# A change to a kernel

A Trainium2 kernel in raw Bass. Each change is traced through the code before it is run; then its result is given, and at the end why.

## The inputs

From the reference program:

~~~python
kernel_name = 'mk_cond_resid_d2_seqx_r4_0b37c4'
~~~

The reference program's inputs, by name, type and shape:

~~~text
x: float32 [8, 256, 256]
cond_1024: float32 [8, 256]
L0_cond_weight: float32 [256, 256]
L1_cond_Wxz: float32 [256, 256]
L1_cond_bxz: float32 [256]
L1_cond_Whz: float32 [256, 256]
L1_cond_bhz: float32 [256]
L1_cond_Wxr: float32 [256, 256]
L1_cond_bxr: float32 [256]
L1_cond_Whr: float32 [256, 256]
L1_cond_bhr: float32 [256]
L1_cond_Wxh: float32 [256, 256]
L1_cond_bxh: float32 [256]
L1_cond_Whh: float32 [256, 256]
L1_cond_bhh: float32 [256]
L1_cond_Whq: float32 [256, 256]
L1_cond_bhq: float32 [256]
~~~

## The kernel

This version passes the check below. Lines that stand in the diff are not repeated here, as marked.

~~~python
import concourse.bass as bass
from concourse import mybir
from contextlib import ExitStack
def modulated_linear_then_gru(
    nc: bass.Bass,
    x_cm: bass.AP,
    cond_cm: bass.AP,
    w_mod_cm: bass.AP,
    w_in_cm: bass.AP,
    w_rec_cm: bass.AP,
    w_out_cm: bass.AP,
    gate_bias: bass.AP,
    out_bias: bass.AP,
    out: bass.AP,
):
    fp32 = mybir.dt.float32
    bf16 = mybir.dt.bfloat16
    ALU = mybir.AluOpType
    ACT = mybir.ActivationFunctionType
    P = 128
    KC = x_cm.shape[1]
# ... lines 22 to 31 stand in the diff
    ctx = ExitStack()
# ... lines 33 to 48 stand in the diff
        bias_hi = sb("bias_hi", [96, 3, C], bf16)
        bias_rest = sb("bias_rest", [96, 3, C])
# ... lines 51 to 92 stand in the diff
        x1_ready = sem("x1_ready")
        y_ready = sem("y_ready")
# ... lines 95 to 190 stand in the diff
            def own(ins):
# ... lines 192 to 374 stand in the diff
    import concourse.bacc as bacc
    from concourse.bass_utils import run_bass_kernel_spmd
    def channel_major(a):
        return np.ascontiguousarray(np.asarray(a).T.reshape(-1, 128, a.shape[0]).transpose(1, 0, 2))
    x = np.asarray(inputs["x"])
    nb, nt, nch = x.shape
    w = {g: (inputs[f"L1_cond_Wx{g}"], inputs[f"L1_cond_Wh{g}"]) for g in "rzh"}
    bias = np.zeros((96, 3, nch), x.dtype)
    for i, g in enumerate("rzh"):
        for row in (0, 32, 64):
            bias[row, i] = inputs[f"L1_cond_bx{g}"]
            bias[row + 1, i] = inputs[f"L1_cond_bh{g}"]
    arrays = {
        "x_cm": channel_major(x.transpose(1, 0, 2).reshape(nt * nb, nch)),
        "cond_cm": channel_major(inputs["cond_1024"]),
        "w_mod_cm": channel_major(np.asarray(inputs["L0_cond_weight"]).T),
        "w_in_cm": np.ascontiguousarray(np.stack([channel_major(w[g][0]) for g in "rzh"], 1)),
        "w_rec_cm": np.ascontiguousarray(np.stack([channel_major(w[g][1]) for g in "rzh"], 1)),
        "w_out_cm": channel_major(inputs["L1_cond_Whq"]),
        "gate_bias": bias,
        "out_bias": np.ascontiguousarray(np.asarray(inputs["L1_cond_bhq"]).reshape(-1, 128).T),
# ... lines 396 to 402 stand in the diff
~~~

## The check

Each version is built for the chip and then run in the instruction-level simulator with its race detector on. The run must end, and the outputs must be finite and agree with the reference within bounds. A version can fail by a data race, a semaphore race, a deadlock, NaN or inf, wrong values, a read of memory that it has not written, or a refusal by the build. The simulator fills memory that was never written with NaN and refuses most reads of bytes that still belong to an earlier tile.

## Change 1, to the kernel above

~~~diff
--- before.py
+++ after.py
@@ -22,10 +22,14 @@
     C = P * KC
     B = cond_cm.shape[2]
     T = x_cm.shape[2] // B
-    HALF = 8
-    HC = HALF * B
-    BLOCK = 2 * HALF
-    ITERS = T // BLOCK
+    BLOCK = 16
+    BC = BLOCK * B
+    BODY = 2 * BLOCK
+    ITERS = T // BODY
+    NB = T // BLOCK
+    GROUPS = 4
+    GC = T * B // GROUPS
+    PARTS = 3
     R, Z, G = 0, 1, 2
     EPS = 1e-8
     SCALE = float(C) ** -0.5
@@ -33,16 +37,18 @@
     with ctx:
         def sb(name, shape, dt=fp32):
             return ctx.enter_context(nc.sbuf_tensor(name, shape, dt))
-        def pb(name, shape):
-            return ctx.enter_context(nc.psum_tensor(name, shape, fp32))
+        def pb(name):
+            return ctx.enter_context(nc.psum_tensor(name, [P, 512], fp32))
         def sem(name):
             return ctx.enter_context(nc.semaphore(name))
         x = sb("x", [P, KC, T * B])
-        x1 = sb("x1", [P, KC, T * B])
+        x1 = sb("x1", [P, KC, (1 + NB + 1) * BC])
         cond = sb("cond", [P, KC, B])
         w_mod = sb("w_mod", [P, KC, C])
         w_in = sb("w_in", [P, 3, KC, C])
         w_rec = sb("w_rec", [P, 3, KC, C])
+        w_rest = sb("w_rest", [P, 3, KC, C])
+        w_part = [sb(f"w_part{i}", [P, 3, KC, C], bf16) for i in range(PARTS)]
         w_out = sb("w_out", [P, KC, C])
         bq = sb("bq", [P, KC])
         bias = sb("bias", [96, 3, C])
@@ -51,42 +57,53 @@
         bias_mid = sb("bias_mid", [96, 3, C], bf16)
         bias_rest2 = sb("bias_rest2", [96, 3, C])
         bias_parts = sb("bias_parts", [96, 3, C], bf16)
-        ones = sb("ones", [96, HC], bf16)
+        ones = sb("ones", [96, BC], bf16)
         ys = sb("ys", [P, KC, B])
         ys_sq = sb("ys_sq", [P, KC, B])
         w_mod_sq = sb("w_mod_sq", [P, KC, C])
         d_sq = sb("d_sq", [P, KC, B])
         minus_half = sb("minus_half", [P, KC, B])
         d = sb("d", [P, KC, B])
-        xs = sb("xs", [P, 2, KC, HALF, B])
-        lin = sb("lin", [P, 2, KC, HALF, B])
-        hidden = sb("hidden", [P, KC, BLOCK, B, 2])
+        xs = sb("xs", [P, KC, T, B])
+        lin = sb("lin", [P, KC, T, B])
+        hidden = sb("hidden", [P, KC, BODY, PARTS, B, 2])
+        r_hidden = sb("r_hidden", [P, KC, PARTS, B])
         r_gate = sb("r_gate", [P, KC, B])
+        z_sum = sb("z_sum", [P, KC, B])
+        z_pre = sb("z_pre", [P, KC, B])
         z_gate = sb("z_gate", [P, KC, B])
-        r_hidden = sb("r_hidden", [P, KC, B])
         scan_mul = sb("scan_mul", [P, KC, B, 2])
         scan_add = sb("scan_add", [P, KC, B, 2])
-        result = sb("result", [P, KC, BLOCK * B])
-        chunk_bank = [[pb(f"chunk_bank{p}{k}", [P, 512]) for k in range(KC)] for p in range(2)]
-        z_bank = [pb(f"z_bank{p}", [P, 512]) for p in range(2)]
-        y_bank = pb("y_bank", [P, 512])
-        lin_bank = pb("lin_bank", [P, 512])
+        result = sb("result", [P, 2, KC, BC])
+        hidden_bf = hidden[:, :, :, :, :, :].rearrange("p k s g b two -> p k s (g b two)").bitcast(bf16)
+        r_hidden_bf = r_hidden[:, :, :, :].rearrange("p k g b -> p k (g b)").bitcast(bf16)
+        def h_parts(k, slot, lo, hi):
+            return hidden_bf[:, k, slot, 4 * B * lo + 3:4 * B * hi:4]
+        def rh_parts(k, lo, hi):
+            return r_hidden_bf[:, k, 2 * B * lo + 1:2 * B * hi:2]
+        chunk_bank = [[pb(f"chunk_bank{p}{k}") for k in range(KC)] for p in range(2)]
+        z_bank = [pb(f"z_bank{p}") for p in range(2)]
+        z_rec_bank = pb("z_rec_bank")
+        y_bank = pb("y_bank")
+        lin_bank = [chunk_bank[1], [z_bank[1], y_bank]]
         def pre(parity, gate, m, lo, hi):
             if gate == Z:
-                return z_bank[parity][:, m * HC + lo * B:m * HC + hi * B]
-            at = 0 if gate == R else HC
+                return z_bank[parity][:, m * BC + lo * B:m * BC + hi * B]
+            at = 0 if gate == R else BC
             return chunk_bank[parity][m][:, at + lo * B:at + hi * B]
         ld_cond, ld_wmod, ld_bias, ld_bq = sem("ld_cond"), sem("ld_wmod"), sem("ld_bias"), sem("ld_bq")
-        ld_x = [sem(f"ld_x{i}") for i in range(4)]
+        ld_x = [sem(f"ld_x{i}") for i in range(GROUPS)]
         ld_win, ld_wrec, ld_wout = sem("ld_win"), sem("ld_wrec"), sem("ld_wout")
         dve_step = sem("dve_step")
+        ys_ready = sem("ys_ready")
         wsq_ready = sem("wsq_ready")
         dsq_ready = sem("dsq_ready")
         d_sq_ready = sem("d_sq_ready")
         exponent_ready = sem("exponent_ready")
         d_ready = sem("d_ready")
         bias_ready = sem("bias_ready")
-        ys_ready = sem("ys_ready")
+        part_ready = sem("part_ready")
+        rest_ready = sem("rest_ready")
         xs_ready = sem("xs_ready")
         linp_ready = sem("linp_ready")
         lin_ready = sem("lin_ready")
@@ -95,96 +112,78 @@
         res_ready = sem("res_ready")
         stored = sem("stored")
         pre_r = [sem(f"pre_r{k}") for k in range(KC)]
-        pre_z = sem("pre_z")
+        rec_z = sem("rec_z")
         pre_g = [sem(f"pre_g{k}") for k in range(KC)]
         r_ready = [sem(f"r_ready{k}") for k in range(KC)]
         z_ready = sem("z_ready")
         g_ready = [sem(f"g_ready{k}") for k in range(KC)]
         rh_ready = [sem(f"rh_ready{k}") for k in range(KC)]
+        rh_rest = sem("rh_rest")
+        rh_rest2 = sem("rh_rest2")
+        z_summed = sem("z_summed")
+        pre_z = sem("pre_z")
         gates_ready = sem("gates_ready")
         h_ready = [sem(f"h_ready{k}") for k in range(KC)]
+        h_rest = sem("h_rest")
+        h_rest2 = sem("h_rest2")
         block = ctx.enter_context(nc.Block())
         @block.sync
         def _(sp):
-            quarter = T * B // 4
             sp.dma_start(cond[:, :, :], cond_cm).then_inc(ld_cond, 16)
-            sp.dma_start(x[:, :, 0:quarter], x_cm[:, :, 0:quarter]).then_inc(ld_x[0], 16)
-            sp.dma_start(w_in[:, :, :, :], w_in_cm).then_inc(ld_win, 16)
-            for i in range(1, 4):
-                at = slice(i * quarter, (i + 1) * quarter)
+            sp.dma_start(x[:, :, 0:GC], x_cm[:, :, 0:GC]).then_inc(ld_x[0], 16)
+            sp.dma_start(w_rec[:, :, :, :], w_rec_cm).then_inc(ld_wrec, 16)
+            for i in range(1, GROUPS):
+                at = slice(i * GC, (i + 1) * GC)
                 sp.dma_start(x[:, :, at], x_cm[:, :, at]).then_inc(ld_x[i], 16)
-            sp.wait_ge(res_ready, KC)
-            sp.dma_start(out[:, :, 0:HC], result[:, :, HC:2 * HC]).then_inc(stored, 16)
-            with sp.Fori(1, ITERS) as it:
-                sp.wait_ge(res_ready, it * (2 * KC) + KC)
-                sp.dma_start(out[:, :, bass.ds(it * (2 * HC) - HC, 2 * HC)], result[:, :, :]).then_inc(stored, 16)
-            sp.wait_ge(res_ready, ITERS * 2 * KC)
-            sp.dma_start(out[:, :, T * B - HC:T * B], result[:, :, 0:HC]).then_inc(stored, 16)
-            sp.wait_ge(stored, 16 * (ITERS + 1))
+            sp.dma_start(w_out[:, :, :], w_out_cm).then_inc(ld_wout, 16)
+            def store(n, parity):
+                sp.wait_ge(res_ready, (n + 1) * KC)
+                sp.dma_start(out[:, :, bass.ds(n * BC, BC)], result[:, 1 - parity, :, :]).then_inc(stored, 16)
+            with sp.Fori(0, ITERS) as it:
+                for p in range(2):
+                    store(it * 2 + p, p)
+            store(NB, 0)
+            sp.wait_ge(stored, 16 * (NB + 1))
         @block.gpsimd
         def _(pool):
-            def scale_x(n, parity):
-                cols = bass.ds(n * HC, HC)
-                for k in range(KC):
-                    mul = nc.gpsimd.tensor_tensor(
-                        xs[:, parity, k, :, :], x[:, k, cols].rearrange("p (t b) -> p t b", b=B),
-                        ys[:, k, :].unsqueeze(1).to_broadcast([P, HALF, B]), ALU.mult)
-                mul.then_inc(xs_ready, 1)
-            def add_x(n, parity):
-                cols = bass.ds(n * HC, HC)
-                for k in range(KC):
-                    add = nc.gpsimd.tensor_tensor(
-                        x1[:, k, cols].rearrange("p (t b) -> p t b", b=B), lin[:, parity, k, :, :],
-                        x[:, k, cols].rearrange("p (t b) -> p t b", b=B), ALU.add)
-                add.then_inc(x1_ready, 1)
             nc.gpsimd.memset(minus_half[:, :, :], -0.5).then_inc(exponent_ready, 1)
+            nc.gpsimd.memset(x1[:, :, 0:BC], 0.0)
+            nc.gpsimd.memset(x1[:, :, (1 + NB) * BC:], 0.0).then_inc(x1_ready, 1)
             pool.wait_ge(exponent_ready, 1)
-            pool.wait_ge(ys_ready, 1)
-            pool.wait_ge(ld_x[0], 16)
-            scale_x(0, 0)
-            scale_x(1, 1)
             pool.wait_ge(d_sq_ready, 1)
             nc.gpsimd.tensor_tensor(d[:, :, :], d_sq[:, :, :], minus_half[:, :, :], ALU.pow).then_inc(d_ready, 1)
-            for n in range(2):
-                pool.wait_ge(lin_ready, n + 1)
-                add_x(n, n)
-            pool.wait_ge(linp_ready, 1)
-            scale_x(2, 0)
-            for i in range(1, 4):
-                pool.wait_ge(ld_x[i], 16)
-            def block_steps(it, last):
-                for p in range(2):
-                    n = it * 2 + p
-                    if not (last and p == 1):
-                        pool.wait_ge(linp_ready, n + 2)
-                        scale_x(n + 3, (p + 1) % 2)
-                    pool.wait_ge(lin_ready, n + 3)
-                    add_x(n + 2, p)
-            with pool.Fori(0, ITERS - 2) as it:
-                block_steps(it, False)
-            block_steps(ITERS - 2, True)
+            for i in range(GROUPS):
+                pool.wait_ge(lin_ready, i + 1)
+                for k in range(KC):
+                    add = nc.gpsimd.tensor_tensor(
+                        x1[:, k, BC + i * GC:BC + (i + 1) * GC],
+                        lin[:, k, :, :].rearrange("p t b -> p (t b)")[:, i * GC:(i + 1) * GC],
+                        x[:, k, i * GC:(i + 1) * GC], ALU.add)
+                add.then_inc(x1_ready, 1)
         @block.scalar
         def _(act):
             act.dma_start(w_mod[:, :, :], w_mod_cm).then_inc(ld_wmod, 16)
             act.dma_start(bias[:, :, :], gate_bias).then_inc(ld_bias, 16)
-            act.dma_start(w_rec[:, :, :, :], w_rec_cm).then_inc(ld_wrec, 16)
-            act.dma_start(w_out[:, :, :], w_out_cm).then_inc(ld_wout, 16)
+            act.dma_start(w_in[:, :, :, :], w_in_cm).then_inc(ld_win, 16)
             act.dma_start(bq[:, :], out_bias).then_inc(ld_bq, 16)
-            def step(it, s):
-                t = it * BLOCK + s
-                p, j = s // HALF, s % HALF
-                for k in range(KC):
-                    act.wait_ge(pre_r[k], t + 1)
-                    nc.scalar.activation(r_gate[:, k, :], pre(p, R, k, j, j + 1), ACT.Sigmoid).then_inc(r_ready[k], 1)
-                act.wait_ge(pre_z, t + 1)
-                zp = z_bank[p][:, 0:KC * HC].rearrange("p (k c) -> p k c", k=KC)[:, :, j * B:(j + 1) * B]
-                nc.scalar.activation(z_gate[:, :, :], zp, ACT.Sigmoid).then_inc(z_ready, 1)
-                for k in range(KC):
-                    act.wait_ge(pre_g[k], t + 1)
-                    nc.scalar.activation(scan_add[:, k, :, 0], pre(p, G, k, j, j + 1), ACT.Tanh).then_inc(g_ready[k], 1)
+            act.wait_ge(ld_wrec, 16)
+            nc.scalar.activation(w_part[0][:, :, :, :], w_rec[:, :, :, :], ACT.Copy).then_inc(part_ready, 1)
+            act.wait_ge(rest_ready, 1)
+            nc.scalar.activation(w_part[1][:, :, :, :], w_rest[:, :, :, :], ACT.Copy).then_inc(part_ready, 1)
             with act.Fori(0, ITERS) as it:
-                for s in range(BLOCK):
-                    step(it, s)
+                for s in range(BODY):
+                    t = it * BODY + s
+                    p, j = s // BLOCK, s % BLOCK
+                    for k in range(KC):
+                        act.wait_ge(pre_r[k], t + 1)
+                        nc.scalar.activation(r_gate[:, k, :], pre(p, R, k, j, j + 1),
+                                             ACT.Sigmoid).then_inc(r_ready[k], 1)
+                    act.wait_ge(pre_z, t + 1)
+                    nc.scalar.activation(z_gate[:, :, :], z_pre[:, :, :], ACT.Sigmoid).then_inc(z_ready, 1)
+                    for k in range(KC):
+                        act.wait_ge(pre_g[k], t + 1)
+                        nc.scalar.activation(scan_add[:, k, :, 0], pre(p, G, k, j, j + 1),
+                                             ACT.Tanh).then_inc(g_ready[k], 1)
         @block.vector
         def _(dve):
             done = [0]
@@ -192,183 +191,239 @@
                 done[0] += 1
                 ins.then_inc(dve_step, 1)
                 dve.wait_ge(dve_step, done[0])
+            def h_word(slot, part, k=slice(0, KC)):
+                return hidden[:, k, slot, part, :, 1]
+            def split_h(slot, t1):
+                for k in range(KC):
+                    dve.wait_ge(h_ready[k], t1)
+                nc.vector.tensor_tensor(h_word(slot, 1), h_word(slot, 0), h_high(slot, 0), ALU.subtract
+                                        ).then_inc(h_rest, 1)
+                dve.wait_ge(h_rest, t1)
+                nc.vector.tensor_tensor(h_word(slot, 2), h_word(slot, 1), h_high(slot, 1), ALU.subtract
+                                        ).then_inc(h_rest2, 1)
+            def h_high(slot, part):
+                return hidden_bf[:, :, slot, 4 * B * part + 3:4 * B * (part + 1):4]
             dve.wait_ge(ld_cond, 16)
             own(nc.vector.tensor_scalar(ys[:, :, :], cond[:, :, :], SCALE, None, ALU.mult))
-            nc.vector.tensor_copy(ys[:, :, :], ys[:, :, :]).then_inc(ys_ready, 1)
-            dve.wait_ge(ys_ready, 1)
-            own(nc.vector.tensor_tensor(ys_sq[:, :, :], ys[:, :, :], ys[:, :, :], ALU.mult))
-            for k in range(KC):
-                nc.vector.tensor_copy(hidden[:, k, BLOCK - 1, :, 1], cond[:, k, :]).then_inc(h_ready[k], 1)
+            nc.vector.tensor_tensor(ys_sq[:, :, :], ys[:, :, :], ys[:, :, :], ALU.mult).then_inc(ys_ready, 1)
             dve.wait_ge(ld_wmod, 16)
             nc.vector.tensor_tensor(w_mod_sq[:, :, :], w_mod[:, :, :], w_mod[:, :, :], ALU.mult).then_inc(wsq_ready, 1)
+            def scale_x(i):
+                dve.wait_ge(ld_x[i], 16)
+                steps = slice(i * T // GROUPS, (i + 1) * T // GROUPS)
+                for k in range(KC):
+                    mul = nc.vector.tensor_tensor(
+                        xs[:, k, steps, :], x[:, k, i * GC:(i + 1) * GC].rearrange("p (t b) -> p t b", b=B),
+                        ys[:, k, :].unsqueeze(1).to_broadcast([P, T // GROUPS, B]), ALU.mult)
+                mul.then_inc(xs_ready, 1)
+            def modulate(i):
+                dve.wait_ge(linp_ready, i + 1)
+                steps = slice(i * T // GROUPS, (i + 1) * T // GROUPS)
+                for k in range(KC):
+                    mul = nc.vector.tensor_tensor(
+                        lin[:, k, steps, :], lin_bank[i % 2][k][:, :].rearrange("p (t b) -> p t b", b=B),
+                        d[:, k, :].unsqueeze(1).to_broadcast([P, T // GROUPS, B]), ALU.mult)
+                mul.then_inc(lin_ready, 1)
+            scale_x(0)
+            own(nc.vector.memset(hidden[:, :, :, :, :, :], 0.0))
+            for k in range(KC):
+                nc.vector.tensor_copy(h_word(BODY - 1, 0, k), cond[:, k, :]).then_inc(h_ready[k], 1)
+            dve.wait_ge(dsq_ready, 1)
+            nc.vector.tensor_scalar(d_sq[:, :, :], z_rec_bank[:, 0:KC * B].rearrange("p (k b) -> p k b", k=KC),
+                                    EPS, None, ALU.add).then_inc(d_sq_ready, 1)
+            split_h(BODY - 1, 1)
             nc.vector.memset(scan_mul[:, :, :, :], 0.0)
             own(nc.vector.memset(ones[:, :], 1.0))
-            dve.wait_ge(dsq_ready, 1)
-            sums = lin_bank[:, 0:KC * B].rearrange("p (k b) -> p k b", k=KC)
-            nc.vector.tensor_scalar(d_sq[:, :, :], sums, EPS, None, ALU.add).then_inc(d_sq_ready, 1)
-            dve.wait_ge(ld_bias, 16)
-            own(nc.vector.tensor_copy(bias_hi[:, :, :], bias[:, :, :]))
-            own(nc.vector.tensor_tensor(bias_rest[:, :, :], bias[:, :, :], bias_hi[:, :, :], ALU.subtract))
-            own(nc.vector.tensor_copy(bias_mid[:, :, :], bias_rest[:, :, :]))
-            own(nc.vector.tensor_tensor(bias_rest2[:, :, :], bias_rest[:, :, :], bias_mid[:, :, :], ALU.subtract))
-            nc.vector.tensor_copy(bias_parts[0:32, :, :], bias_hi[0:32, :, :])
-            nc.vector.tensor_copy(bias_parts[32:64, :, :], bias_mid[32:64, :, :])
-            nc.vector.tensor_copy(bias_parts[64:96, :, :], bias_rest2[64:96, :, :]).then_inc(bias_ready, 1)
-            def modulate(n, parity):
-                prod = lin_bank[:, 0:KC * HC].rearrange("p (k t b) -> p k t b", k=KC, b=B)
-                dve.wait_ge(linp_ready, n + 1)
-                for k in range(KC):
-                    mul = nc.vector.tensor_tensor(
-                        lin[:, parity, k, :, :], prod[:, k, :, :],
-                        d[:, k, :].unsqueeze(1).to_broadcast([P, HALF, B]), ALU.mult)
-                mul.then_inc(lin_ready, 1)
+            for i in range(1, GROUPS):
+                scale_x(i)
+                if i == 1:
+                    dve.wait_ge(d_ready, 1)
+                modulate(i - 1)
+                if i == 1:
+                    dve.wait_ge(ld_bias, 16)
+                    own(nc.vector.tensor_copy(bias_hi[:, :, :], bias[:, :, :]))
+                    own(nc.vector.tensor_tensor(bias_rest[:, :, :], bias[:, :, :], bias_hi[:, :, :], ALU.subtract))
+                    own(nc.vector.tensor_copy(bias_mid[:, :, :], bias_rest[:, :, :]))
+                    own(nc.vector.tensor_tensor(bias_rest2[:, :, :], bias_rest[:, :, :], bias_mid[:, :, :],
+                                                ALU.subtract))
+                    nc.vector.tensor_copy(bias_parts[0:32, :, :], bias_hi[0:32, :, :])
+                    nc.vector.tensor_copy(bias_parts[32:64, :, :], bias_mid[32:64, :, :])
+                    nc.vector.tensor_copy(bias_parts[64:96, :, :], bias_rest2[64:96, :, :]).then_inc(bias_ready, 1)
+                if i == 2:
+                    dve.wait_ge(part_ready, 1)
+                    nc.vector.tensor_tensor(w_rest[:, :, :, :], w_rec[:, :, :, :], w_part[0][:, :, :, :],
+                                            ALU.subtract).then_inc(rest_ready, 1)
+            modulate(GROUPS - 1)
+            dve.wait_ge(part_ready, 2)
+            nc.vector.tensor_tensor(w_part[2][:, :, :, :], w_rest[:, :, :, :], w_part[1][:, :, :, :],
+                                    ALU.subtract).then_inc(rest_ready, 1)
+            dve.wait_ge(ld_bq, 16)
             def finish(n, parity, k):
-                at = HC * (1 - parity)
                 nc.vector.scalar_tensor_tensor(
-                    out=result[:, k, at:at + HC], in0=y_bank[:, k * HC:(k + 1) * HC], scalar=bq[:, k:k + 1],
-                    in1=x1[:, k, bass.ds(n * HC, HC)], op0=ALU.add, op1=ALU.add).then_inc(res_ready, 1)
-            dve.wait_ge(d_ready, 1)
-            for n in range(2):
-                modulate(n, n)
-            dve.wait_ge(ld_bq, 16)
-            def block_steps(it, first, last):
-                for s in range(BLOCK):
-                    t = it * BLOCK + s
-                    p, j = s // HALF, s % HALF
+                    out=result[:, 1 - parity, k, :], in0=y_bank[:, k * BC:(k + 1) * BC], scalar=bq[:, k:k + 1],
+                    in1=x1[:, k, bass.ds(n * BC, BC)], op0=ALU.add, op1=ALU.add).then_inc(res_ready, 1)
+            with dve.Fori(0, ITERS) as it:
+                for s in range(BODY):
+                    t = it * BODY + s
+                    p, j = s // BLOCK, s % BLOCK
                     n = it * 2 + p
-                    before = (s - 1) % BLOCK
+                    before = (s - 1) % BODY
                     for k in range(KC):
-                        dve.wait_ge(h_ready[k], t + 1)
                         dve.wait_ge(r_ready[k], t + 1)
-                        nc.vector.tensor_tensor(r_hidden[:, k, :], r_gate[:, k, :], hidden[:, k, before, :, 1],
+                        nc.vector.tensor_tensor(r_hidden[:, k, 0, :], r_gate[:, k, :], h_word(before, 0, k),
                                                 ALU.mult).then_inc(rh_ready[k], 1)
-                    if j == 3 and not (last):
-                        modulate(n + 2, p)
-                    if j in (4, 5) and not (first and p == 0):
-                        if j == 4:
-                            dve.wait_ge(y_ready, n)
-                            if p == 0:
-                                dve.wait_ge(stored, it * 16)
-                            elif first:
-                                pass
-                        finish(n - 1, 1 - p, j - 4)
+                    dve.wait_ge(rh_ready[1], t + 1)
+                    nc.vector.tensor_tensor(r_hidden[:, :, 1, :], r_hidden[:, :, 0, :],
+                                            r_hidden_bf[:, :, 1:2 * B:2], ALU.subtract).then_inc(rh_rest, 1)
+                    dve.wait_ge(rh_rest, t + 1)
+                    nc.vector.tensor_tensor(r_hidden[:, :, 2, :], r_hidden[:, :, 1, :],
+                                            r_hidden_bf[:, :, 2 * B + 1:4 * B:2], ALU.subtract).then_inc(rh_rest2, 1)
+                    dve.wait_ge(rec_z, t + 1)
+                    nc.vector.tensor_reduce(
+                        z_sum[:, :, :],
+                        z_rec_bank[:, 0:KC * PARTS * B].rearrange("p (m g b) -> p m b g", m=KC, g=PARTS),
+                        axis=mybir.AxisListType.X, op=ALU.add).then_inc(z_summed, 1)
+                    dve.wait_ge(z_summed, t + 1)
+                    nc.vector.tensor_tensor(
+                        z_pre[:, :, :], z_sum[:, :, :],
+                        z_bank[p][:, 0:KC * BC].rearrange("p (m c) -> p m c", m=KC)[:, :, j * B:(j + 1) * B],
+                        ALU.add).then_inc(pre_z, 1)
+                    if j in (8, 9):
+                        if j == 8:
+                            dve.wait_ge(y_ready, n + 1)
+                        finish(n, p, j - 8)
                     dve.wait_ge(z_ready, t + 1)
-                    nc.vector.tensor_tensor(scan_add[:, :, :, 1], z_gate[:, :, :], hidden[:, :, before, :, 1],
-                                            ALU.mult).then_inc(gates_ready, 1)
+                    nc.vector.tensor_tensor(scan_add[:, :, :, 1], z_gate[:, :, :], h_word(before, 0),
+                                            ALU.mult)
                     nc.vector.tensor_scalar(scan_mul[:, :, :, 1], z_gate[:, :, :], -1.0, 1.0, ALU.mult,
                                             ALU.add).then_inc(gates_ready, 1)
-                    dve.wait_ge(gates_ready, 2 * t + 2)
+                    dve.wait_ge(gates_ready, t + 1)
                     for k in range(KC):
                         dve.wait_ge(g_ready[k], t + 1)
                         nc.vector.tensor_tensor_scan(
-                            hidden[:, k, s, :, :].rearrange("p b two -> p (b two)"),
+                            hidden[:, k, s, 0, :, :].rearrange("p b two -> p (b two)"),
                             scan_mul[:, k, :, :].rearrange("p b two -> p (b two)"),
                             scan_add[:, k, :, :].rearrange("p b two -> p (b two)"),
                             0.0, ALU.mult, ALU.add).then_inc(h_ready[k], 1)
-            block_steps(0, True, False)
-            with dve.Fori(1, ITERS - 1) as it:
-                block_steps(it, False, False)
-            block_steps(ITERS - 1, False, True)
-            dve.wait_ge(y_ready, 2 * ITERS)
-            dve.wait_ge(stored, ITERS * 16)
+                    split_h(s, t + 2)
+            dve.wait_ge(y_ready, NB + 1)
             for k in range(KC):
-                finish(2 * ITERS - 1, 1, k)
+                finish(NB, 0, k)
         @block.tensor
         def _(pe):
-            def product(bank_cols, w, m, moving, first, last=True):
-                for k in range(KC):
-                    mm = nc.tensor.matmul(bank_cols, w[:, k, m * P:(m + 1) * P], moving(k),
+            def product(cols, w, m, moving, first):
+                for k in range(KC):
+                    mm = nc.tensor.matmul(cols, w[:, k, m * P:(m + 1) * P], moving(k),
                                           start=(first and k == 0), stop=True, skip_group_check=True)
                 return mm
-            def mod_product(parity, m):
-                return product(lin_bank[:, m * HC:(m + 1) * HC], w_mod, m,
-                               lambda k: xs[:, parity, k, :, :].rearrange("p t b -> p (t b)"), m == 0)
-            def in_product(n, parity, gate, m):
-                cols = pre(parity, gate, m, 0, HALF)
-                first = (gate == R) or (gate == Z and m == 0)
-                product(cols, w_in[:, gate, :, :], m, lambda k: x1[:, k, bass.ds(n * HC, HC)], first)
-                return nc.tensor.matmul(cols, bias_parts[:, gate, m * P:(m + 1) * P], ones[:, :],
-                                        start=False, stop=True, skip_group_check=True)
-            def out_product(parity, m):
-                return product(y_bank[:, m * HC:(m + 1) * HC], w_out, m,
-                               lambda k: hidden[:, k, parity * HALF:(parity + 1) * HALF, :, 1]
-                               .rearrange("p t b -> p (t b)"), m == 0)
-            def rec_tile(parity, gate, m, k, j, moving):
-                return nc.tensor.matmul(pre(parity, gate, m, j, j + 1), w_rec[:, gate, k, m * P:(m + 1) * P], moving,
-                                        start=False, stop=True, skip_group_check=True)
+            def in_tile(n, parity, gate, m, k):
+                first = k == 0 and (gate == R or (gate == Z and m == 0))
+                return nc.tensor.matmul(pre(parity, gate, m, 0, BLOCK), w_in[:, gate, k, m * P:(m + 1) * P],
+                                        x1[:, k, bass.ds((n + 1) * BC, BC)],
+                                        start=first, stop=True, skip_group_check=True)
+            def in_bias(parity, gate, m):
+                return nc.tensor.matmul(pre(parity, gate, m, 0, BLOCK), bias_parts[:, gate, m * P:(m + 1) * P],
+                                        ones[:, :], start=False, stop=True, skip_group_check=True)
+            def out_tile(parity, m, k):
+                return nc.tensor.matmul(y_bank[:, m * BC:(m + 1) * BC], w_out[:, k, m * P:(m + 1) * P],
+                                        hidden[:, k, parity * BLOCK:(parity + 1) * BLOCK, 0, :, 1],
+                                        start=(m == 0 and k == 0), stop=True, skip_group_check=True)
+            def rec(cols, gate, m, k, wp, moving, first=False):
+                return nc.tensor.matmul(cols, w_part[wp][:, gate, k, m * P:(m + 1) * P], moving,
+                                        start=first, stop=True, skip_group_check=True)
+            pe.wait_ge(ys_ready, 1)
             pe.wait_ge(wsq_ready, 1)
             for m in range(KC):
-                mm = product(lin_bank[:, m * B:(m + 1) * B], w_mod_sq, m, lambda k: ys_sq[:, k, :], m == 0)
+                mm = product(z_rec_bank[:, m * B:(m + 1) * B], w_mod_sq, m, lambda k: ys_sq[:, k, :], m == 0)
             mm.then_inc(dsq_ready, 1)
-            pe.wait_ge(d_sq_ready, 1)
-            for n in range(2):
-                pe.wait_ge(xs_ready, n + 1)
-                if n:
-                    pe.wait_ge(lin_ready, n)
+            pe.wait_ge(ld_wmod, 16)
+            for i in range(GROUPS):
+                pe.wait_ge(xs_ready, i + 1)
+                if i >= 2:
+                    pe.wait_ge(lin_ready, i - 1)
                 for m in range(KC):
-                    mm = mod_product(n, m)
+                    mm = product(lin_bank[i % 2][m][:, :], w_mod, m,
+                                 lambda k: xs[:, k, i * T // GROUPS:(i + 1) * T // GROUPS, :]
+                                 .rearrange("p t b -> p (t b)"), True)
                 mm.then_inc(linp_ready, 1)
-            pe.wait_ge(ld_win, 16)
-            pe.wait_ge(bias_ready, 1)
-            pe.wait_ge(x1_ready, 1)
-            for gate in (R, Z, G):
-                for m in range(KC):
-                    in_product(0, 0, gate, m)
-            pe.wait_ge(ld_wrec, 16)
+                if i == 1:
+                    pe.wait_ge(ld_win, 16)
+                    pe.wait_ge(bias_ready, 1)
+                    pe.wait_ge(x1_ready, 2)
+                    for gate in (R, Z, G):
+                        for m in range(KC):
+                            for k in range(KC):
+                                in_tile(0, 0, gate, m, k)
+                            in_bias(0, gate, m)
+            pe.wait_ge(lin_ready, GROUPS)
+            pe.wait_ge(x1_ready, 1 + GROUPS)
+            pe.wait_ge(part_ready, 2)
+            pe.wait_ge(rest_ready, 2)
             pe.wait_ge(ld_wout, 16)
-            def block_steps(it, first, last):
-                for s in range(BLOCK):
-                    t = it * BLOCK + s
-                    p, j = s // HALF, s % HALF
+            OUT_AT = {1: (0, 0), 2: (0, 1), 3: (1, 0), 4: (1, 1)}
+            IN_AT = {j: c for j, c in zip((0, 5, 6, 7, 8, 9, 10, 11, 12, 13, 14, 15),
+                                          [(g, m, k) for g in (R, Z, G) for m in range(KC) for k in range(KC)])}
+            FIRST_PART = ((0, 0), (1, 0), (0, 1), (1, 1))
+            with pe.Fori(0, ITERS) as it:
+                for s in range(BODY):
+                    t = it * BODY + s
+                    p, j = s // BLOCK, s % BLOCK
                     n = it * 2 + p
-                    before = (s - 1) % BLOCK
-                    pe.wait_ge(h_ready[0], t + 1)
-                    rec_tile(p, R, 0, 0, j, hidden[:, 0, before, :, 1])
-                    if not (first and s == 0):
-                        pe.wait_ge(g_ready[1], t)
-                    rec_tile(p, R, 1, 0, j, hidden[:, 0, before, :, 1])
-                    pe.wait_ge(h_ready[1], t + 1)
-                    rec_tile(p, R, 0, 1, j, hidden[:, 1, before, :, 1]).then_inc(pre_r[0], 1)
-                    rec_tile(p, R, 1, 1, j, hidden[:, 1, before, :, 1]).then_inc(pre_r[1], 1)
-                    for k in range(KC):
-                        for m in range(KC):
-                            mm = rec_tile(p, Z, m, k, j, hidden[:, k, before, :, 1])
-                    mm.then_inc(pre_z, 1)
-                    pe.wait_ge(rh_ready[0], t + 1)
-                    rec_tile(p, G, 0, 0, j, r_hidden[:, 0, :])
-                    pe.wait_ge(r_ready[1], t + 1)
-                    rec_tile(p, G, 1, 0, j, r_hidden[:, 0, :])
-                    pe.wait_ge(rh_ready[1], t + 1)
-                    rec_tile(p, G, 0, 1, j, r_hidden[:, 1, :]).then_inc(pre_g[0], 1)
-                    rec_tile(p, G, 1, 1, j, r_hidden[:, 1, :]).then_inc(pre_g[1], 1)
-                    if j < 2:
-                        if not last:
-                            if j == 0:
-                                pe.wait_ge(xs_ready, n + 3)
-                                pe.wait_ge(lin_ready, n + 2)
-                            mm = mod_product(p, j)
-                            if j == 1:
-                                mm.then_inc(linp_ready, 1)
-                    elif not (last and p == 1):
-                        if j == 2:
-                            pe.wait_ge(x1_ready, n + 2)
-                        gate, m = ((R, 0), (R, 1), (Z, 0), (Z, 1), (G, 0), (G, 1))[j - 2]
-                        in_product(n + 1, 1 - p, gate, m)
-                    if j in (0, 1) and not (first and p == 0):
-                        if j == 0 and not (first and p == 1):
-                            pe.wait_ge(res_ready, KC * (n - 1))
-                        mm = out_product(1 - p, j)
-                        if j == 1:
+                    before = (s - 1) % BODY
+                    for k, m in FIRST_PART:
+                        if m == 0:
+                            pe.wait_ge(h_ready[k], t + 1)
+                        for wp in range(PARTS):
+                            rec(pre(p, R, m, j, j + 1), R, m, k, wp, h_parts(k, before, 0, 1))
+                    pe.wait_ge(h_rest, t + 1)
+                    for m in range(KC):
+                        for k in range(KC):
+                            for wp in range(2):
+                                rec(pre(p, R, m, j, j + 1), R, m, k, wp, h_parts(k, before, 1, 2))
+                    pe.wait_ge(h_rest2, t + 1)
+                    for m in range(KC):
+                        for k in range(KC):
+                            mm = rec(pre(p, R, m, j, j + 1), R, m, k, 0, h_parts(k, before, 2, 3))
+                        mm.then_inc(pre_r[m], 1)
+                    for m in range(KC):
+                        for k in range(KC):
+                            for wp in range(3):
+                                mm = rec(z_rec_bank[:, m * PARTS * B:(m + 1) * PARTS * B], Z, m, k, wp,
+                                         h_parts(k, before, 0, PARTS), m == 0 and k == 0 and wp == 0)
+                    mm.then_inc(rec_z, 1)
+                    for k, m in FIRST_PART:
+                        if m == 0:
+                            pe.wait_ge(rh_ready[k], t + 1)
+                        for wp in range(PARTS):
+                            rec(pre(p, G, m, j, j + 1), G, m, k, wp, rh_parts(k, 0, 1))
+                    pe.wait_ge(rh_rest, t + 1)
+                    for m in range(KC):
+                        for k in range(KC):
+                            for wp in range(2):
+                                rec(pre(p, G, m, j, j + 1), G, m, k, wp, rh_parts(k, 1, 2))
+                    pe.wait_ge(rh_rest2, t + 1)
+                    for m in range(KC):
+                        for k in range(KC):
+                            mm = rec(pre(p, G, m, j, j + 1), G, m, k, 0, rh_parts(k, 2, 3))
+                        mm.then_inc(pre_g[m], 1)
+                    if j in OUT_AT:
+                        m, k = OUT_AT[j]
+                        if m == 0 and k == 0 and p == 1:
+                            pe.wait_ge(res_ready, n * KC)
+                        mm = out_tile(1 - p, m, k)
+                        if m == KC - 1 and k == KC - 1:
                             mm.then_inc(y_ready, 1)
-            block_steps(0, True, False)
-            with pe.Fori(1, ITERS - 1) as it:
-                block_steps(it, False, False)
-            block_steps(ITERS - 1, False, True)
+                    if j in IN_AT:
+                        gate, m, k = IN_AT[j]
+                        in_tile(n + 1, 1 - p, gate, m, k)
+                        if k == KC - 1:
+                            in_bias(1 - p, gate, m)
             for k in range(KC):
                 pe.wait_ge(h_ready[k], T + 1)
-            pe.wait_ge(res_ready, KC * (2 * ITERS - 1))
+            pe.wait_ge(res_ready, KC * NB)
             for m in range(KC):
-                mm = out_product(1, m)
+                for k in range(KC):
+                    mm = out_tile(1, m, k)
             mm.then_inc(y_ready, 1)
 def kernel(**inputs):
     import numpy as np
@@ -396,7 +451,7 @@
     }
     nc = bacc.Bacc("TRN2", target_bir_lowering=False, num_devices=1)
     args = [nc.dram_tensor(k, a.shape, mybir.dt.from_np(a.dtype), kind="ExternalInput").ap() for k, a in arrays.items()]
-    out = nc.dram_tensor("out_cm", (128, nch // 128, nt * nb), mybir.dt.from_np(x.dtype), kind="ExternalOutput").ap()
+    out = nc.dram_tensor("out_cm", (128, nch // 128, (nt + 16) * nb), mybir.dt.from_np(x.dtype), kind="ExternalOutput").ap()
     modulated_linear_then_gru(nc, *args, out)
     got = run_bass_kernel_spmd(nc, [arrays], core_ids=[0]).results[0]["out_cm"]
-    return np.ascontiguousarray(got.reshape(128, nch // 128, nt, nb).transpose(3, 2, 1, 0).reshape(nb, nt, nch))
+    return np.ascontiguousarray(got[:, :, 16 * nb:].reshape(128, nch // 128, nt, nb).transpose(3, 2, 1, 0).reshape(nb, nt, nch))
~~~

### Trace

**Step 1. Hunks in order.**
- Constants: BLOCK 16, BC = 16·B, a loop body of 32 steps, NB = T/16, four groups, PARTS 3.
- SBUF: `x1` gains one pad block at each end. `w_rest`, `w_part`, `z_sum` and `z_pre` are new. `xs`, `lin`, `hidden`, `r_hidden` and `result` are reshaped.
- PSUM: four `chunk_bank`, two `z_bank`, `z_rec_bank`, `y_bank`. `lin_bank` becomes aliases of some of them.
- Semaphores: `part_ready`, `rest_ready`, `rec_z`, `rh_rest`, `rh_rest2`, `z_summed`, `h_rest`, `h_rest2`.
- sync: stores NB+1 blocks, alternating halves of `result`.
- gpsimd: pads `x1` and adds by group. scalar: makes two weight parts and reads `z_pre`.
- vector: scaling, splitting of h and r·h, the z sum, `finish` at j = 8 and 9.
- tensor: bf16 products by part, one input tile per step.
- host: the output has 16 extra steps, and the first 16 are dropped.

**Step 2. PSUM space and shapes.** The banks are 4 + 2 + 1 + 1 = 8 of 2 KiB each, exactly the eight available. The code uses KC = 2. `lin_bank[..][:, :]` has 512 columns and receives GC columns, so T·B = 2048. R and G in one chunk bank need 2·BC ≤ 512, so B ≤ 16. With B = 8: BC = 128, T = 256, NB = 16, ITERS = 8. SBUF then holds about 16 KiB for each of `x`, `xs` and `lin`, 18 for `x1`, 12 for `hidden`, and about 30 for weights and parts. That is far below 208 KiB.

**Step 3. Do the bf16 views name the right halves?** Word (g, b, 1) of `hidden` is fp32 index 2(gB+b)+1, and its high half is bf16 index 4(gB+b)+3. `4 * B * lo + 3:4 * B * hi:4` gives exactly those. For `r_hidden` the high half is 2(gB+b)+1, which matches. The views truncate, and the subtraction uses the same truncated view, so each residual is exact. Three 8-bit pieces cover 24 bits. R and G keep six of nine products (total order up to 2), and Z keeps nine. Values hold.

**Step 4. Setup order.** Could it deadlock? PE produces dsq, vector adds EPS, gpsimd makes `d`, and vector then modulates group 0. PE group 1 needs `xs_ready` 2, issued before `modulate(0)`. PE then waits `bias_ready` (vector, after `modulate(0)`) and `x1_ready` 2 (pads plus first add). At i = 2 PE needs `lin_ready` 1, already given. Vector's `part_ready` 1 needs only ACT and `ld_wrec`. ACT's second part needs `rest_ready` 1. The chain moves forward throughout.

**Step 5. Bank reuse in setup.** Group 0 uses `chunk_bank[1]`; group 1 uses `z_bank[1]` and `y_bank`. `in_tile(0, 0, ...)` writes only parity 0 banks. Group 2 waits on `lin_ready` 1 and group 3 on 2. `pe.wait_ge(lin_ready, GROUPS)` closes the aliases before the recurrence.

**Step 6. Accumulation bits.** The PSUM page of the Trainium skill says that a starting matmul clears bits over the whole bank in its quadrants. R at k = 0 starts each chunk bank before its G columns are written, and Z at m = 0 starts the z bank. In `z_rec_bank` only m = 0, k = 0, wp = 0 starts, so m = 1 overwrites first and then adds. `y_bank` starts at m = 0, k = 0. The sums are right.

**Step 7. Bank collisions in a step.** At t = 0, ACT reads chunk 0 after `pre_r[0]`, while PE moves to chunk 1 and then `z_rec_bank`. G into chunk 0 waits `rh_ready[0]`, which follows `r_ready[0]`. G into chunk 1 follows `rh_ready[1]`. R of the next step waits `h_ready[k]`, which follows `g_ready[k]`. The reduce of `z_rec_bank` follows `rec_z`, and the next write follows `h_rest2`. The first input tile of block n+1, at j = 0, lands in banks whose last reader precedes `h_ready`. No unordered pair appears.

**Step 8. Hidden and split.** `split_h(BODY - 1, 1)` brings `h_rest` to 1, and step t brings it to t+2, so PE's t+1 is met. Vector's dropped `h_ready` wait before r·h is replaced by those inside `split_h`. `r_hidden` is rewritten at t+1 only after `pre_r`, issued behind all G matmuls of t. `gates_ready` now counts once, on the later of two instructions in a strict FIFO queue.

**Step 9. Output indices.** At n = 0, `out_tile(1, ...)` reads slots 16..31, cleared by the memset except slot 31, which holds cond. `finish(0)` reads the zero pad of `x1`, so block 0 is finite junk and the host drops it. `finish(NB)` reads block NB, the last real x. The last `in_tile` reads block NB+1, the rear pad. For a middle trip, n = 5 stores block 4 of the answer. `y_ready` n+1 matches one increment per block.

**Step 10. Operand form.** `out_tile` gives a moving operand of 16 × B with a slot stride of 6B words against a flat output of BC columns. Element counts agree, and each later dim is a step in the partition. Whether the builder demands equal ranks is not shown by these lines.

**Step 11. Who protects `result`?** Is a half free before it is rewritten? `finish(0, 0, k)` writes `result[:, 1]`; sync waits `res_ready` 2 and issues a DMA reading `result[:, 1, :, :]` with `stored` += 16. `finish(1)` uses half 0. `finish(2, 0, k)` writes `result[:, 1]` again, at step 32 + 8. Before it vector waits only `y_ready` 3. The old `dve.wait_ge(stored, it * 16)` and the one before the tail are both removed. The sole remaining wait is sync's own `sp.wait_ge(stored, 16 * (NB + 1))`.

**Step 12. Is there an indirect path?** An edge would have to go from completion of the DMA to vector. No engine other than sync waits on `stored`, and sync increments nothing that vector, PE, ACT or gpsimd waits on once the loads are done. PE's `res_ready` wait proves that `finish` wrote, not that the DMA has read. The DMA page of the Trainium skill gives the completion semaphore as the ordering available. About 32 recurrence steps separate the two accesses, so the bytes would probably be correct in time, but nothing orders read and rewrite. The same holds for every n ≥ 2, and for `finish(NB, 0)` against store NB−2.

**Step 13. Weighing.** The unordered overwrite of `result` is present on every schedule, and a detector that works from semaphore order should report it at the third block. Values, counts and banks otherwise hold. The remaining doubts are the operand rank in `out_tile` and a detector that looks only at overlap in time. The forecast is a data race between the store DMA of block 0 and `finish(2)`.

Verdict before the run: it fails with a data race (chance of passing: 23 in 100).

### Result

The version failed with a data race.

~~~text
RaceCondition: Single-core race (core 0)
WRITE(result) without proper synchronization with prior op READ(result) that updates stored to 16, but this WRITE only waited on stored >= 0. The prior op is SDMA packets on HWDGE queue of SP (qSPDynamicHW) engines 0,1,2,3,4,5,6,7,8,9,10,11,12,13,14,15 (#7 on engine 0).
Prior Instruction I-75 :  SP DMACopy out=[dt.float32@out_cm_set:R[SP_tmp_73][[2176, 256], [1, 1], [1, 128]], R64[SP_bcreg1_lo:SP_bcreg1_hi]] in=[dt.float32@result_set+256:[[512, 128], [128, 2], [1, 128]], R64[SP_bcreg1_lo:SP_bcreg1_hi]] queue=qSPDynamicHW mode=Copy oob_is_err=True cce_op=AluOpType.bypass single_packet=False ant_dge_precooked=False  update:S[stored]+=16
Current Instruction I-820 : DVE TensorScalarPtr out=[dt.float32@result_set+256:[[512, 128], [1, 128]]] in=[dt.float32@y_bank_set:[[512, 128], [1, 128]], dt.float32@bq_set:[[2, 128], [1, 1]], dt.float32@x1_set:R[DVE_tmp_825][[4608, 128], [1, 128]]] op0=AluOpType.add reverse0=False op1=AluOpType.add reverse1=False apply_transpose=False is_tensor_scalar_addr=False is_scalar_tensor_tensor=True is_tensor_tensor_scan=False negate_second_output=False  update:S[res_ready]++1
~~~

## Trying a fix

Steps 11 and 12 found this: I-75 is the store reading `result[:, 1, :, :]`, at offset 256, and I-820 is `finish` rewriting that half with `stored >= 0`. The tail `finish(NB, 0, k)` has the same slip. Vector must wait for store completions.

~~~diff
--- before.py
+++ after.py
@@ -292,4 +292,5 @@
                         if j == 8:
                             dve.wait_ge(y_ready, n + 1)
+                            dve.wait_ge(stored, n * 16)
                         finish(n, p, j - 8)
                     dve.wait_ge(z_ready, t + 1)
@@ -308,4 +309,5 @@
                     split_h(s, t + 2)
             dve.wait_ge(y_ready, NB + 1)
+            dve.wait_ge(stored, NB * 16)
             for k in range(KC):
                 finish(NB, 0, k)
~~~

At `finish(n)` exactly n stores have been issued, so `n * 16` requires all of them; a count of only n-1 could be filled by the newer store's increments. Store n follows `finish(n)` through `res_ready`, so its increments come after the wait and no cycle arises. The tail waits for NB stores. The zero count at n = 0 is harmless. The main risk is a fault in later blocks or in the values that the race hid. Chance of passing: 88 in 100.

The patched version passed the check.

The run confirms that waiting for stores before both `finish` sites satisfies the check; it was not run on a chip. The patch cures the fault but adds order: `finish(n)` needs only store n-2, yet also waits for store n-1, which reads the other half, so their overlap is given up. The forecast's "exactly n stores have been issued" is false: at most n, since sync may lag behind `res_ready`. By the code the tail hunk is not needed beside the loop hunk: the wait at `finish(NB - 1)` already covers store NB-2, and the tail wait adds only store NB-1, which reads the other half. Neither hunk was run alone.

## Why change 1 failed

The rule comes from the message and the DMA page of the Trainium skill: a wait for the full completion count orders a DMA with later work, and here nothing else orders the store with vector's rewrite. The old kernel had that order from `dve.wait_ge(stored, it * 16)` and, before the tail, `dve.wait_ge(stored, ITERS * 16)`. A chip has no such order either. In the loop, damage would need a store delayed by about 32 recurrence steps; whether that happens on a chip was not run.

The trace in hindsight. The forecast of the trace was right, and for the right cause. Steps 11 and 12 decided it by listing every wait on `stored` and finding no indirect edge.

One slip: step 1 says "one input tile per step", but `IN_AT` names 12 of each 16 steps, with none at j = 1 to 4. It did not affect the verdict.

Step 2 took B = 8 as an assumption. The message bears out BC = 128 and NB = 16: the output row is 2176 = 17·128 and the `x1` row is 4608 = 2·18·128. With `BC = BLOCK * B`, B is 8. Step 10's doubt about the operand rank in `out_tile` is settled for the build and simulator, since the patched version keeps it and passes. Step 13's doubt about the detector is settled too: it reported missing semaphore order.

To carry over. When a change rewrites how an output buffer is double-buffered, list every wait on the store's completion semaphore and check that the rewrite of each half is ordered, directly or through other engines' waits, after the full completion of the previous store from that half. Where the stores share one semaphore, check also that a newer store's increments cannot fill the count.
